# Tower matmuls for the next-to-last batch tile moved one unit earlier, and the first hidden layer's accumulation reordered

A Trainium2 kernel in raw Bass, reviewed for correctness before it was run.

## The reference

~~~python
import numpy as np
import jax
import jax.numpy as jnp
def _softmax(x, axis=-1):
    return jax.nn.softmax(x, axis=axis)
def _gelu(x):
    return jax.nn.gelu(x, approximate=True)
def _silu(x):
    return jax.nn.silu(x)
def _sigmoid(x):
    return jax.nn.sigmoid(x)
def _layernorm(x, axis=-1, eps=1e-05):
    m = jnp.mean(x, axis=axis, keepdims=True)
    v = jnp.var(x, axis=axis, keepdims=True)
    return (x - m) / jnp.sqrt(v + eps)
def _scatter_add(tgt, idx, src, axis=0):
    return tgt.at[idx].add(src)
def _segment_sum(src, seg, n):
    return jax.ops.segment_sum(src, seg, n)
kernel_name = 'mk_dlrm_tower_d1_rec_r8_a10dfa'
def setup_inputs(seed: int=0):
    np.random.seed(seed)
    _w = jnp.asarray
    def _rec_inputs():
        import jax
        import jax.numpy as jnp
        _tk = jax.random.key(seed)
        dense_ctx = jax.random.normal(jax.random.fold_in(_tk, 190), (1024, 16), jnp.float32)
        ids = jnp.stack([jax.random.randint(jax.random.fold_in(_tk, 200 + f), (1024,), 0, v, jnp.int32) for f, v in enumerate([12500, 125000, 125000, 12500, 1250, 125000, 1250, 1000, 1000, 12500, 1000, 1000, 12500, 1250, 1000, 1250, 1000, 125000, 1250, 1250, 125000, 1000, 125000, 1250, 1000, 12500, 1000, 1250, 1250, 1250, 1250, 125000])], axis=1)
        tbl_0 = 0.05 * jax.random.normal(jax.random.fold_in(_tk, 500 + 0), (12500, 32), jnp.float32)
        tbl_1 = 0.05 * jax.random.normal(jax.random.fold_in(_tk, 500 + 1), (125000, 32), jnp.float32)
        tbl_2 = 0.05 * jax.random.normal(jax.random.fold_in(_tk, 500 + 2), (125000, 32), jnp.float32)
        tbl_3 = 0.05 * jax.random.normal(jax.random.fold_in(_tk, 500 + 3), (12500, 32), jnp.float32)
        tbl_4 = 0.05 * jax.random.normal(jax.random.fold_in(_tk, 500 + 4), (1250, 32), jnp.float32)
        tbl_5 = 0.05 * jax.random.normal(jax.random.fold_in(_tk, 500 + 5), (125000, 32), jnp.float32)
        tbl_6 = 0.05 * jax.random.normal(jax.random.fold_in(_tk, 500 + 6), (1250, 32), jnp.float32)
        tbl_7 = 0.05 * jax.random.normal(jax.random.fold_in(_tk, 500 + 7), (1000, 32), jnp.float32)
        tbl_8 = 0.05 * jax.random.normal(jax.random.fold_in(_tk, 500 + 8), (1000, 32), jnp.float32)
        tbl_9 = 0.05 * jax.random.normal(jax.random.fold_in(_tk, 500 + 9), (12500, 32), jnp.float32)
        tbl_10 = 0.05 * jax.random.normal(jax.random.fold_in(_tk, 500 + 10), (1000, 32), jnp.float32)
        tbl_11 = 0.05 * jax.random.normal(jax.random.fold_in(_tk, 500 + 11), (1000, 32), jnp.float32)
        tbl_12 = 0.05 * jax.random.normal(jax.random.fold_in(_tk, 500 + 12), (12500, 32), jnp.float32)
        tbl_13 = 0.05 * jax.random.normal(jax.random.fold_in(_tk, 500 + 13), (1250, 32), jnp.float32)
        tbl_14 = 0.05 * jax.random.normal(jax.random.fold_in(_tk, 500 + 14), (1000, 32), jnp.float32)
        tbl_15 = 0.05 * jax.random.normal(jax.random.fold_in(_tk, 500 + 15), (1250, 32), jnp.float32)
        tbl_16 = 0.05 * jax.random.normal(jax.random.fold_in(_tk, 500 + 16), (1000, 32), jnp.float32)
        tbl_17 = 0.05 * jax.random.normal(jax.random.fold_in(_tk, 500 + 17), (125000, 32), jnp.float32)
        tbl_18 = 0.05 * jax.random.normal(jax.random.fold_in(_tk, 500 + 18), (1250, 32), jnp.float32)
        tbl_19 = 0.05 * jax.random.normal(jax.random.fold_in(_tk, 500 + 19), (1250, 32), jnp.float32)
        tbl_20 = 0.05 * jax.random.normal(jax.random.fold_in(_tk, 500 + 20), (125000, 32), jnp.float32)
        tbl_21 = 0.05 * jax.random.normal(jax.random.fold_in(_tk, 500 + 21), (1000, 32), jnp.float32)
        tbl_22 = 0.05 * jax.random.normal(jax.random.fold_in(_tk, 500 + 22), (125000, 32), jnp.float32)
        tbl_23 = 0.05 * jax.random.normal(jax.random.fold_in(_tk, 500 + 23), (1250, 32), jnp.float32)
        tbl_24 = 0.05 * jax.random.normal(jax.random.fold_in(_tk, 500 + 24), (1000, 32), jnp.float32)
        tbl_25 = 0.05 * jax.random.normal(jax.random.fold_in(_tk, 500 + 25), (12500, 32), jnp.float32)
        tbl_26 = 0.05 * jax.random.normal(jax.random.fold_in(_tk, 500 + 26), (1000, 32), jnp.float32)
        tbl_27 = 0.05 * jax.random.normal(jax.random.fold_in(_tk, 500 + 27), (1250, 32), jnp.float32)
        tbl_28 = 0.05 * jax.random.normal(jax.random.fold_in(_tk, 500 + 28), (1250, 32), jnp.float32)
        tbl_29 = 0.05 * jax.random.normal(jax.random.fold_in(_tk, 500 + 29), (1250, 32), jnp.float32)
        tbl_30 = 0.05 * jax.random.normal(jax.random.fold_in(_tk, 500 + 30), (1250, 32), jnp.float32)
        tbl_31 = 0.05 * jax.random.normal(jax.random.fold_in(_tk, 500 + 31), (125000, 32), jnp.float32)
        _rk = jax.random.fold_in(_tk, 7)
        W_top1 = 0.0606339 * jax.random.normal(jax.random.fold_in(_tk, 801), (272, 512), jnp.float32)
        W_top2 = 0.0441942 * jax.random.normal(jax.random.fold_in(_tk, 802), (512, 256), jnp.float32)
        W_top3 = 0.0625 * jax.random.normal(jax.random.fold_in(_tk, 803), (256, 1), jnp.float32)
        b_top1 = jnp.zeros((512,), jnp.float32)
        b_top2 = jnp.zeros((256,), jnp.float32)
        return (dense_ctx, ids, tbl_0, tbl_1, tbl_2, tbl_3, tbl_4, tbl_5, tbl_6, tbl_7, tbl_8, tbl_9, tbl_10, tbl_11, tbl_12, tbl_13, tbl_14, tbl_15, tbl_16, tbl_17, tbl_18, tbl_19, tbl_20, tbl_21, tbl_22, tbl_23, tbl_24, tbl_25, tbl_26, tbl_27, tbl_28, tbl_29, tbl_30, tbl_31, W_top1, b_top1, W_top2, b_top2, W_top3)
    dense_ctx, ids, tbl_0, tbl_1, tbl_2, tbl_3, tbl_4, tbl_5, tbl_6, tbl_7, tbl_8, tbl_9, tbl_10, tbl_11, tbl_12, tbl_13, tbl_14, tbl_15, tbl_16, tbl_17, tbl_18, tbl_19, tbl_20, tbl_21, tbl_22, tbl_23, tbl_24, tbl_25, tbl_26, tbl_27, tbl_28, tbl_29, tbl_30, tbl_31, W_top1, b_top1, W_top2, b_top2, W_top3 = _rec_inputs()
    def _L0_rec_setup():
        import jax, jax.numpy as jnp
        import numpy as np
        B, N, K = (256, 32, 32)
        CIN_SIZE = [128, 128]
        key = jax.random.key(seed)
        k1, k2, k3 = jax.random.split(key, 3)
        inputs = jax.random.normal(k1, (B, N, K), dtype=jnp.float32)
        W0 = jax.random.normal(k2, (N * N, CIN_SIZE[0]), dtype=jnp.float32) * 0.04
        W1 = jax.random.normal(k3, (N * CIN_SIZE[0], CIN_SIZE[1]), dtype=jnp.float32) * 0.02
        return {'inputs': inputs, 'W0': W0, 'W1': W1}
    _L0_rec_all = _L0_rec_setup()
    _L0_rec_in = {k: v for k, v in _L0_rec_all.items() if k in ('W0', 'W1')}
    del _L0_rec_all
    return {'dense_ctx': dense_ctx, 'ids': ids, 'tbl_0': tbl_0, 'tbl_1': tbl_1, 'tbl_2': tbl_2, 'tbl_3': tbl_3, 'tbl_4': tbl_4, 'tbl_5': tbl_5, 'tbl_6': tbl_6, 'tbl_7': tbl_7, 'tbl_8': tbl_8, 'tbl_9': tbl_9, 'tbl_10': tbl_10, 'tbl_11': tbl_11, 'tbl_12': tbl_12, 'tbl_13': tbl_13, 'tbl_14': tbl_14, 'tbl_15': tbl_15, 'tbl_16': tbl_16, 'tbl_17': tbl_17, 'tbl_18': tbl_18, 'tbl_19': tbl_19, 'tbl_20': tbl_20, 'tbl_21': tbl_21, 'tbl_22': tbl_22, 'tbl_23': tbl_23, 'tbl_24': tbl_24, 'tbl_25': tbl_25, 'tbl_26': tbl_26, 'tbl_27': tbl_27, 'tbl_28': tbl_28, 'tbl_29': tbl_29, 'tbl_30': tbl_30, 'tbl_31': tbl_31, 'W_top1': W_top1, 'b_top1': b_top1, 'W_top2': W_top2, 'b_top2': b_top2, 'W_top3': W_top3, 'L0_rec_W0': _L0_rec_in['W0'], 'L0_rec_W1': _L0_rec_in['W1']}
def reference(dense_ctx, ids, tbl_0, tbl_1, tbl_2, tbl_3, tbl_4, tbl_5, tbl_6, tbl_7, tbl_8, tbl_9, tbl_10, tbl_11, tbl_12, tbl_13, tbl_14, tbl_15, tbl_16, tbl_17, tbl_18, tbl_19, tbl_20, tbl_21, tbl_22, tbl_23, tbl_24, tbl_25, tbl_26, tbl_27, tbl_28, tbl_29, tbl_30, tbl_31, W_top1, b_top1, W_top2, b_top2, W_top3, L0_rec_W0, L0_rec_W1):
    import jax
    import jax.numpy as jnp
    def _L0_rec_ref(inputs, W0, W1):
        import jax, jax.numpy as jnp
        import numpy as np
        B, N, K = (256, 32, 32)
        CIN_SIZE = [128, 128]
        b, n, k = inputs.shape
        x = inputs
        res = []
        for W in (W0, W1):
            prev = x.shape[1]
            z = jnp.einsum('bhd,bmd->bhmd', inputs, x).reshape(b, n * prev, k)
            x = jnp.einsum('bpd,pj->bjd', z, W)
            res.append(x)
        out = jnp.sum(jnp.concatenate(res, axis=1), axis=-1)
        return out
    e = jnp.stack([tbl_0[ids[:, 0]], tbl_1[ids[:, 1]], tbl_2[ids[:, 2]], tbl_3[ids[:, 3]], tbl_4[ids[:, 4]], tbl_5[ids[:, 5]], tbl_6[ids[:, 6]], tbl_7[ids[:, 7]], tbl_8[ids[:, 8]], tbl_9[ids[:, 9]], tbl_10[ids[:, 10]], tbl_11[ids[:, 11]], tbl_12[ids[:, 12]], tbl_13[ids[:, 13]], tbl_14[ids[:, 14]], tbl_15[ids[:, 15]], tbl_16[ids[:, 16]], tbl_17[ids[:, 17]], tbl_18[ids[:, 18]], tbl_19[ids[:, 19]], tbl_20[ids[:, 20]], tbl_21[ids[:, 21]], tbl_22[ids[:, 22]], tbl_23[ids[:, 23]], tbl_24[ids[:, 24]], tbl_25[ids[:, 25]], tbl_26[ids[:, 26]], tbl_27[ids[:, 27]], tbl_28[ids[:, 28]], tbl_29[ids[:, 29]], tbl_30[ids[:, 30]], tbl_31[ids[:, 31]]], axis=1)
    z = _L0_rec_ref(e, L0_rec_W0, L0_rec_W1)
    z = z.reshape(z.shape[0], -1)
    h = jnp.concatenate([z, dense_ctx], axis=1)
    h = jnp.maximum(h @ W_top1 + b_top1, 0.0)
    h = jnp.maximum(h @ W_top2 + b_top2, 0.0)
    y = h @ W_top3
    return y
_drawn_inputs = setup_inputs
def setup_inputs(seed=0):
    import zlib
    import numpy as np
    out = dict(_drawn_inputs(seed))
    spreads = {'b_top1': (0.0, 0.1), 'b_top2': (0.0, 0.1)}
    factors = {'tbl_0': 4.61,
     'tbl_1': 4.969,
     'tbl_2': 4.815,
     'tbl_3': 5.208,
     'tbl_4': 4.885,
     'tbl_5': 4.97,
     'tbl_6': 4.971,
     'tbl_7': 5.186,
     'tbl_8': 5.024,
     'tbl_9': 4.932,
     'tbl_10': 4.631,
     'tbl_11': 5.052,
     'tbl_12': 5.215,
     'tbl_13': 4.79,
     'tbl_14': 4.898,
     'tbl_15': 4.766,
     'tbl_16': 5.259,
     'tbl_17': 5.055,
     'tbl_18': 5.463,
     'tbl_19': 5.092,
     'tbl_20': 4.78,
     'tbl_21': 4.988,
     'tbl_22': 5.023,
     'tbl_23': 5.026,
     'tbl_24': 5.037,
     'tbl_25': 4.935,
     'tbl_26': 4.587,
     'tbl_27': 5.153,
     'tbl_28': 5.121,
     'tbl_29': 5.042,
     'tbl_30': 4.735,
     'tbl_31': 4.638,
     'L0_rec_W1': 8.0}
    for name, (base, spread) in spreads.items():
        noise = np.random.default_rng([zlib.crc32(name.encode()), seed]).standard_normal(out[name].shape)
        drawn = base * np.exp(spread * noise) if base else spread * noise
        out[name] = jnp.asarray(drawn.astype(out[name].dtype))
    for name, factor in factors.items():
        out[name] = (out[name] * factor).astype(out[name].dtype)
    return out
~~~

## The kernel before

This version passed the check below.

~~~python
import concourse.bass as bass
from concourse import mybir
from contextlib import ExitStack
import itertools
F32 = mybir.dt.float32
I32 = mybir.dt.int32
ALU = mybir.AluOpType
ACT = mybir.ActivationFunctionType
P = 128
N_FIELDS = 32
DIM = 32
NQ = 4
HALF = 16
SUB = 8
PAIRS = 24
RING = 12
THIRD = 32
MORE = 16
RTC = 2 * P + MORE
RAB = HALF * HALF
ONES = 16
SLOTS = 59
Y1T = 7
def off(s):
    if s < SUB // 2:
        return SUB * (s - 1)
    return PAIRS + 4 if s == SUB // 2 else SUB * (SUB - s - 1) + s
def pair_columns():
    cols = [None] * RTC
    for p in range(4):
        f0 = SUB * p
        for s in range(1, SUB):
            for i in range(SUB - s):
                cols[32 * p + off(s) + i] = (f0 + i, f0 + i + s)
        for i in range(4):
            cols[32 * p + PAIRS + i] = (f0 + i, f0 + i)
            cols[2 * P + 4 * p + i] = (f0 + 4 + i, f0 + 4 + i)
    for X in range(2):
        for i in range(SUB):
            for k in range(SUB):
                cols[P + 64 * X + SUB * i + k] = (HALF * X + i, HALF * X + SUB + k)
    return cols
def dlrm_cin_tower(nc, dense_t, ids, bases, table, w_top1, w_dense, vec_in, w_top2, w0_cols, w0_rows, w1, out):
    F, D, L = N_FIELDS, DIM, P
    B = out.shape[0]
    ND, H1, H2 = dense_t.shape[0], w_top1.shape[2], w_top2.shape[2]
    TILES = B // P
    UNITS = 4
    UG = 8
    GROUPS = 8
    TRIOS = 3
    SLOTS_TILE = UNITS * TRIOS
    TOTAL = TILES * SLOTS_TILE
    ALL = TILES * UNITS
    C33 = F + 1
    C17 = HALF + 1
    EB = NQ * 2 * C17
    N1, N2 = H1 // P, H2 // P
    NZ = 5
    W1P = 8
    KT = 56
    ctx = ExitStack()
    with ctx:
        def sb(name, shape, dt=F32):
            return ctx.enter_context(nc.sbuf_tensor(name, shape, dt))
        def ps(name, shape):
            return ctx.enter_context(nc.psum_tensor(name, shape, F32))
        def sem(name):
            return ctx.enter_context(nc.semaphore(name))
        def view(t, at, dims):
            return bass.AP(t.tensor, t.offset + at, [list(t.ap[0])] + [list(d) for d in dims])
        ident = sb("ident", [P, P])
        idc = sb("idc", [P, TILES, P // NQ], I32)
        base = sb("base", [P, 1], I32)
        rows = sb("rows", [P, TILES, P // NQ], I32)
        sym = sb("sym", [P, RTC + RAB])
        y1w = sb("y1w", [P, Y1T, P])
        wt1 = sb("wt1", [P, 2, H1])
        wt1d = sb("wt1d", [P, H1])
        wt2 = sb("wt2", [P, N1, H2])
        dT = sb("dT", [P, B])
        vec = sb("vec", [P, N1 + 2 * N2])
        wt3 = sb("wt3", [P, N2, P])
        emb = [sb(f"emb{i}", [P, P // NQ, D]) for i in range(2)]
        eT = sb("eT", [P, 4 * GROUPS * RING])
        eblk = [sb(f"eblk{i}", [P, GROUPS, NQ, 2 * C17]) for i in range(2)]
        zP = [sb(f"zP{i}", [P, GROUPS, P]) for i in range(2)]
        zQ = [sb(f"zQ{i}", [P, GROUPS, 2, 64]) for i in range(2)]
        z3 = [sb(f"z3{i}", [P, GROUPS, THIRD]) for i in range(2)]
        TS = [sb(f"TS{i}", [P, SLOTS, P]) for i in range(2)]
        RT = sb("RT", [P, F, RTC])
        RX = sb("RX", [P, F, RAB])
        QC = sb("QC", [P, HALF, P])
        TH = sb("TH", [P, F, THIRD])
        zf = sb("zf", [P, 2, P])
        h1 = sb("h1", [P, N1, P])
        h2 = sb("h2", [P, N2, P])
        y = [sb(f"y{i}", [1, P]) for i in range(2)]
        w1s = TS[1][:, 0:F, :]
        raw = TS[0][:, 0:5, :].rearrange("p a b -> p (a b)")[:, 0:RTC + RAB]
        raw_y1 = TS[0][:, 5:5 + Y1T, :]
        C = RX[:, :, :].rearrange("p h (x l) -> p (h x) l", l=L)
        PA = [ps(f"PA{i}", [P, 512]) for i in range(2)]
        QB = [ps(f"QB{i}", [P, 512]) for i in range(2)]
        T3 = ps("T3", [P, 512])
        ET = ps("ET", [P, 512])
        WA = ps("WA", [P, 512])
        M = ps("M", [P, N1, P])
        const_s = sem("const_s")
        table_loaded = sem("table_loaded")
        ids_loaded = sem("ids_loaded")
        w0_loaded = sem("w0_loaded")
        y1_loaded = sem("y1_loaded")
        w1_loaded = [sem(f"w1_loaded{i}") for i in range(W1P)]
        tower_loaded = sem("tower_loaded")
        rows_made = sem("rows_made")
        zeroed = sem("zeroed")
        ones_set = sem("ones_set")
        tower_zero = sem("tower_zero")
        sym_made = sem("sym_made")
        y1w_made = sem("y1w_made")
        wt3_made = sem("wt3_made")
        gathered = [[sem(f"gathered{i}{j}") for j in range(UNITS)] for i in range(2)]
        rt_made = sem("rt_made")
        rx_made = sem("rx_made")
        rt_kept = sem("rt_kept")
        rx_kept = sem("rx_kept")
        own_first = [sem(f"own_first{i}") for i in range(2)]
        own_added = [sem(f"own_added{i}") for i in range(2)]
        early_first = sem("early_first")
        late_first = sem("late_first")
        added = sem("added")
        c_made = sem("c_made")
        c_kept = sem("c_kept")
        et_made = sem("et_made")
        eblk_made = sem("eblk_made")
        z_made = sem("z_made")
        p_made = sem("p_made")
        p_kept = sem("p_kept")
        q_made = sem("q_made")
        q_kept = sem("q_kept")
        t3_made = sem("t3_made")
        t3_kept = sem("t3_kept")
        t3_also = sem("t3_also")
        y2_made = sem("y2_made")
        y2_kept = sem("y2_kept")
        y1_made = sem("y1_made")
        y1_kept = sem("y1_kept")
        l1_made = sem("l1_made")
        l1_kept = sem("l1_kept")
        l1_also = sem("l1_also")
        l2_made = sem("l2_made")
        l2_kept = sem("l2_kept")
        l2_also = sem("l2_also")
        y_made = sem("y_made")
        y_kept = sem("y_kept")
        y_stored = [sem(f"y_stored{i}") for i in range(2)]
        def wait(eng, s, value):
            if value > 0:
                eng.wait_ge(s, value)
        END = TILES - 1
        CB = KT // 4
        def trio(r):
            return range(3 * r, min(3 * r + 3, GROUPS))
        ACROSS, REST, REST1 = C33, 50, 58
        def slot_of(kt):
            if kt < F:
                return kt + (kt >= HALF)
            return ACROSS + 1 + kt - F if kt < F + HALF else REST + kt - F - HALF
        Y1_SLOTS = (ONES, ACROSS, REST1, REST + 4, REST + 5, REST + 6, REST + 7)
        C_AT = SLOTS_TILE - 4
        C_TO = (0, 3, 6, 10, CB)
        L1_BANKS = (PA[0][:, 0:P], PA[1][:, 0:P], QB[0][:, 0:P], QB[1][:, 0:P])
        L2_BANKS = (T3[:, 0:P], ET[:, 0:P])
        Y2_TO = (0, 19, 38, KT)
        def early(u):
            return u + 1 if len(EARLY_AT) <= u + 1 < UNITS else None
        EARLY_AT = (8, 18)
        FREE, WITH_W1 = 2 * UG, 12
        block = ctx.enter_context(nc.Block())
        @block.sync
        def _(eng):
            eng.dma_start(idc[:, :, :], ids).then_inc(ids_loaded, 16)
            eng.dma_start(base[:, :], bases).then_inc(ids_loaded, 16)
            eng.dma_start(sym[:, :], w0_cols[0]).then_inc(w0_loaded, 16)
            eng.dma_start(raw, w0_cols[1]).then_inc(w0_loaded, 16)
            per = F // W1P
            for i in range(W1P):
                eng.dma_start(w1s[:, per * i:per * i + per, :], w1[:, per * i:per * i + per, :]).then_inc(w1_loaded[i], 16)
            eng.dma_start(y1w[:, :, :], w0_rows[0]).then_inc(y1_loaded, 16)
            eng.dma_start(raw_y1, w0_rows[1]).then_inc(y1_loaded, 16)
            eng.dma_start(wt1[:, :, :], w_top1).then_inc(tower_loaded, 16)
            eng.dma_start(wt2[:, :, :], w_top2).then_inc(tower_loaded, 16)
            eng.dma_start(vec[:, :], vec_in).then_inc(tower_loaded, 16)
            eng.wait_ge(tower_zero, 3)
            eng.dma_start(wt1d[0:ND, :], w_dense).then_inc(tower_loaded, 16)
            eng.dma_start(dT[0:ND, :], dense_t).then_inc(tower_loaded, 16)
            for k in range(TILES):
                eng.wait_ge(y_kept, k + 1)
                eng.dma_start(out[P * k:P * k + P, :].rearrange("b o -> o b"), y[k % 2][:, :]).then_inc(y_stored[k % 2], 16)
            for par in range(2):
                eng.wait_ge(y_stored[par], 16 * (TILES // 2))
        @block.gpsimd
        def _(eng):
            eng.memset(ident[:, :], 0.0).then_inc(const_s, 1)
            eng.wait_ge(const_s, 1)
            eng.affine_select(out=ident[:, :], in_=ident[:, :], compare_op=ALU.not_equal, fill=1.0,
                              base=0, pattern=[[-1, P]], channel_multiplier=1).then_inc(const_s, 1)
            def pace(n):
                if n < FREE:
                    return
                if n < FREE + WITH_W1:
                    eng.wait_ge(rt_made, SUB + 2 * (n - FREE) + 1)
                    return
                n -= FREE + WITH_W1
                u, x = divmod(n, 10) if n < 10 * UNITS else divmod(n - 2 * UNITS, UG)
                if x < 6:
                    eng.wait_ge(p_made, TRIOS * u + x // 2 + 1)
                else:
                    eng.wait_ge(t3_made, u + 1)
            eng.wait_ge(rows_made, 1)
            for k in range(TILES):
                par = k % 2
                for unit in range(UNITS):
                    wait(eng, et_made, UNITS * (k - 2) + unit + 1)
                    for g in range(UG * unit, UG * unit + UG):
                        pace(P // NQ * k + g)
                        eng.indirect_dma_start(emb[par][:, g, :], None, table,
                                               bass.IndirectOffsetOnAxis(rows[:, k, g:g + 1], 0))\
                           .then_inc(gathered[par][unit], 16)
        @block.scalar
        def _(eng):
            def copy(dst, src):
                return eng.activation(dst, src, ACT.Copy)
            def rt_copy(h):
                eng.wait_ge(rt_made, h + 1)
                copy(RT[:, h, :], PA[h % 2][:, 0:RTC]).then_inc(rt_kept, 1)
            def rx_copy(p):
                eng.wait_ge(rx_made, p + 1)
                copy(RX[:, 2 * p:2 * p + 2, :].rearrange("p h x -> p (h x)"), QB[p % 2][:, :]).then_inc(rx_kept, 1)
            def eblk_copy(u):
                if u == 0:
                    eng.wait_ge(zeroed, 5)
                    eng.wait_ge(ones_set, 4 * NQ)
                eng.wait_ge(et_made, u + 1)
                wait(eng, t3_made, u - 1)
                for v in range(NQ):
                    r = slice(DIM * v, DIM * v + DIM)
                    dst = view(eblk[u % 2][r, :, :, :], 2 * C17 * v + 1, [[EB, GROUPS], [C17, 2], [1, HALF]])
                    copy(dst, ET[r, 0:GROUPS * F].rearrange("p (g x h) -> p g x h", x=2, h=HALF)).then_inc(eblk_made, 1)
                for at, n in ((0, SUB), (SUB, RING - SUB)):
                    copy(view(eT[:, :], at, [[RING, 4 * GROUPS], [1, n]]), view(ET[:, :], 0, [[SUB, 4 * GROUPS], [1, n]])).then_inc(eblk_made, 1)
            def part_copy(t):
                k, j = divmod(t, SLOTS_TILE)
                unit, r = divmod(j, TRIOS)
                n = NQ * len(trio(r))
                b0 = 32 * unit + NQ * trio(r)[0]
                eng.wait_ge(p_made, t + 1)
                if j == 0:
                    wait(eng, y2_made, k - 1)
                    wait(eng, y1_made, k - 1)
                copy(view(TS[k % 2][:, :, :], b0, [[P, C33], [1, n]]), view(PA[t % 2][:, :], 0, [[1, C33], [C33, n]])).then_inc(p_kept, 1)
            def across_copy(u):
                k, unit = divmod(u, UNITS)
                eng.wait_ge(q_made, u + 1)
                for x in range(2):
                    copy(view(TS[k % 2][:, :, :], P * ACROSS + 32 * unit + HALF * x, [[P, C17], [1, HALF]]),
                         view(QB[x][:, :], 0, [[1, C17], [C17, HALF]])).then_inc(q_kept, 1)
            def rest_copies(u, j):
                k, unit = divmod(u, UNITS)
                b0 = 32 * unit + 8 * j
                src = T3[32 * j:32 * j + 32, :]
                eng.wait_ge(t3_made, u + 1)
                for q in range(NQ):
                    copy(view(TS[k % 2][32 * q:32 * q + 32, :, :], P * REST + b0, [[4 * P, 2], [P, 4], [1, 8]]),
                         view(src, q, [[C17, 2], [4, 4], [C33, 8]])).then_inc(t3_also if j >= 2 else t3_kept, 1)
                copy(TS[k % 2][0:32, REST1, b0:b0 + 8], view(src, ONES, [[C33, 8]])).then_inc(t3_also if j >= 2 else t3_kept, 1)
            def c_copy(q):
                eng.wait_ge(c_made, q + 1)
                bank = WA[:, :] if q % 2 else M[:, :, :].rearrange("p a b -> p (a b)")
                copy(C[:, 4 * q:4 * q + 4, :].rearrange("p a l -> p (a l)"), bank).then_inc(c_kept, 1)
            def y2_copy(k):
                eng.wait_ge(y2_made, k + 1)
                wait(eng, l1_made, k)
                copy(zf[:, 1, :], WA[:, 0:P]).then_inc(y2_kept, 1)
            def y1_copy(k):
                eng.wait_ge(y1_made, k + 1)
                wait(eng, l1_made, k)
                copy(zf[:, 0, :], M[:, 0, :]).then_inc(y1_kept, 1)
            def hidden1(k):
                eng.wait_ge(l1_made, k + 1)
                wait(eng, l2_made, k)
                for a in range(N1):
                    eng.activation(h1[:, a, :], M[:, a, :], ACT.Relu, bias=vec[:, a:a + 1]).then_inc(l1_kept, 1)
            def hidden2(k):
                eng.wait_ge(l2_made, k + 1)
                wait(eng, y_made, k)
                for a in range(N2):
                    eng.activation(h2[:, a, :], M[:, a, :], ACT.Relu, bias=vec[:, N1 + a:N1 + a + 1]).then_inc(l2_kept, 1)
            def y_copy(k):
                eng.wait_ge(y_made, k + 1)
                wait(eng, y_stored[k % 2], 16 * (k // 2))
                copy(y[k % 2][:, :], M[0:1, 0, :]).then_inc(y_kept, 1)
            eng.wait_ge(const_s, 2)
            copy(h2[:, 0, 0:1], ident[:, 0:1]).then_inc(table_loaded, 1)
            eng.wait_ge(table_loaded, 1)
            for h in range(F):
                rt_copy(h)
                if h % 2 == 1:
                    rx_copy(h // 2)
                if h in EARLY_AT:
                    eblk_copy(EARLY_AT.index(h))
            eng.wait_ge(tower_loaded, 16 * 5)
            copy(wt3[:, :, 0], vec[:, N1 + N2:]).then_inc(wt3_made, 1)
            for u in range(ALL):
                k, unit = divmod(u, UNITS)
                if early(u) is not None:
                    eblk_copy(early(u))
                if k > 0:
                    eblk_copy(u)
                    if unit == UNITS - 1:
                        y1_copy(k - 1)
                for r in range(TRIOS):
                    t = TRIOS * u + r
                    if k > 0 and r == 0:
                        across_copy(u - 1)
                        for j in range(2, NQ):
                            rest_copies(u - 1, j)
                        if unit == UNITS - 1:
                            hidden1(k - 1)
                    part_copy(t)
                    if k == 0 and r == 0 and u > 0:
                        across_copy(u - 1)
                    if k == 0 and r < 2 and u > 0:
                        for j in ((0, 1), (2, 3))[r]:
                            rest_copies(u - 1, j)
                    if C_AT <= t < SLOTS_TILE:
                        for q in range(C_TO[t - C_AT], C_TO[t - C_AT + 1]):
                            c_copy(q)
                    if k > 0 and unit == UNITS - 1 and r == TRIOS - 1:
                        hidden2(k - 1)
                if k > 0 and unit == UNITS - 2:
                    y2_copy(k - 1)
                if k > 0 and unit == UNITS - 1:
                    y_copy(k - 1)
            across_copy(ALL - 1)
            for j in range(2, NQ):
                rest_copies(ALL - 1, j)
            y1_copy(END)
            y2_copy(END)
            for c in range(0, N1, 2):
                eng.wait_ge(l1_made, END + c + 1)
                eng.activation(h1[:, c, :], L1_BANKS[c], ACT.Relu, bias=vec[:, c:c + 1]).then_inc(l1_kept, 1)
            eng.wait_ge(l2_made, END + 1)
            eng.activation(h2[:, 0, :], L2_BANKS[0], ACT.Relu, bias=vec[:, N1:N1 + 1]).then_inc(l2_kept, 1)
            y_copy(END)
        @block.vector
        def _(eng):
            def add(dst, a, b, s):
                eng.tensor_tensor(dst, a, b, ALU.add).then_inc(s, 1)
            def rt(h, col, dims):
                return view(RT[:, :, :], RTC * h + col, dims)
            def rx(X, h, c, other, by_c, by_h, by_other):
                to_c, to_other = (1, HALF) if X == 0 else (HALF, 1)
                dims = [[to_c, by_c]] + [[RAB * a + to_other * b, n] for a, b, n in zip(by_h[0::2], by_other, by_h[1::2])]
                return view(RX[:, :, :], RAB * (HALF * X + h) + to_c * c + to_other * other, dims)
            def th(c, x, dims):
                return view(TH[:, :, :], THIRD * c + x, dims)
            def apart_across(X, e, c0, cn, second, s_done):
                for s in range(1, SUB) if second else range(0, SUB):
                    n = SUB - s if s else 4
                    dst = rt(HALF * (1 - X) + c0, 32 * (2 * X + e) + (off(s) if s else PAIRS), [[RTC, cn], [1, n]])
                    h, other = (s, 0) if second else (0, s)
                    add(dst, dst, rx(X, SUB * e + h, c0, SUB * e + other, cn, (1, n), (1,)), s_done)
            def both_across(X, c0, cn, second, s_done):
                for s in range(1, SUB) if second else range(0, SUB):
                    n = SUB - s if s else 4
                    dst = rt(HALF * (1 - X) + c0, 64 * X + (off(s) if s else PAIRS), [[RTC, cn], [32, 2], [1, n]])
                    h, other = (s, 0) if second else (0, s)
                    add(dst, dst, rx(X, h, c0, other, cn, (SUB, 2, 1, n), (SUB, 1)), s_done)
            def cross_first(X, c0, cn, s_done):
                dst = rt(HALF * (1 - X) + c0, P + 64 * X, [[RTC, cn], [SUB, SUB], [1, SUB]])
                add(dst, dst, rx(X, 0, c0, SUB, cn, (1, SUB, 0, SUB), (0, 1)), s_done)
            def cross_second(X, c0, cn, s_done):
                add(view(QC[:, :, :], P * c0 + 64 * X, [[P, cn], [SUB, SUB], [1, SUB]]),
                    rt(HALF * (1 - X) + c0, P + 64 * X, [[RTC, cn], [SUB, SUB], [1, SUB]]),
                    rx(X, SUB, c0, 0, cn, (0, SUB, 1, SUB), (1, 0)), s_done)
            def own_adds(X, e, second):
                f, c = (SUB, 1) if e == 0 else (1, SUB)
                for s in range(1, SUB) if second else range(0, SUB):
                    n = SUB - s if s else 4
                    dst = rt(HALF * X + SUB * (1 - e), 32 * (2 * X + e) + (off(s) if s else PAIRS), [[RTC, SUB], [1, n]])
                    h, other = (s, 0) if second else (0, s)
                    add(dst, dst, rt(HALF * X + SUB * e + h, P + 64 * X + f * other, [[c, SUB], [RTC + f, n]]),
                        (own_added if second else own_first)[X])
            def rest_across(X):
                add(th(HALF * (1 - X), SUB * X, [[THIRD, HALF], [4, 2], [1, 4]]),
                    rt(HALF * (1 - X), 2 * P + SUB * X, [[RTC, HALF], [4, 2], [1, 4]]),
                    rx(X, 4, 0, 4, HALF, (SUB, 2, 1, 4), (SUB, 1)), added)
            def rest_own(e):
                f, c = (SUB, 1) if e == 0 else (1, SUB)
                add(th(SUB * (1 - e), 4 * e, [[HALF * THIRD + SUB, 2], [THIRD, SUB], [1, 4]]),
                    rt(SUB * (1 - e), 2 * P + 4 * e, [[HALF * RTC + SUB, 2], [RTC, SUB], [1, 4]]),
                    rt(SUB * e + 4, P + 4 * f, [[HALF * RTC + 64, 2], [c, SUB], [RTC + f, 4]]), added)
            def rest_same(X):
                eng.tensor_copy(th(HALF * X, SUB * X, [[SUB * THIRD + 4, 2], [THIRD, SUB], [1, 4]]),
                                rt(HALF * X, 2 * P + SUB * X, [[SUB * RTC + 4, 2], [RTC, SUB], [1, 4]])).then_inc(added, 1)
            def own_sums(X):
                for e in range(2):
                    own_adds(X, e, False)
                eng.wait_ge(own_first[X], 2 * SUB)
                for e in range(2):
                    own_adds(X, e, True)
            def early_sums():
                eng.wait_ge(rt_kept, HALF + SUB)
                eng.wait_ge(rx_kept, (HALF + SUB) // 2)
                both_across(0, 0, SUB, False, early_first)
                cross_first(0, 0, SUB, early_first)
                apart_across(1, 0, 0, HALF, False, early_first)
                cross_first(1, 0, HALF, late_first)
                eng.wait_ge(early_first, 2 * SUB + 1)
                both_across(0, 0, SUB, True, added)
                cross_second(0, 0, SUB, added)
                apart_across(1, 0, 0, HALF, True, added)
            def late_sums(part):
                if part == 0:
                    eng.wait_ge(rt_kept, F)
                    eng.wait_ge(rx_kept, F // 2)
                    both_across(0, SUB, SUB, False, late_first)
                    cross_first(0, SUB, SUB, late_first)
                    apart_across(1, 1, 0, HALF, False, late_first)
                    for X in range(2):
                        rest_across(X)
                        rest_own(X)
                        rest_same(X)
                if part == 1:
                    own_sums(1)
                if part == 2:
                    eng.wait_ge(late_first, 2 * SUB + 2)
                    both_across(0, SUB, SUB, True, added)
                    cross_second(0, SUB, SUB, added)
                    apart_across(1, 1, 0, HALF, True, added)
                    cross_second(1, 0, HALF, added)
            def field(a, dims):
                return view(ET[:, :], a, dims)
            def copied(a, dims):
                return view(eT[:, :], a, dims)
            def products(u, part):
                parts, sides = 4 * GROUPS, 2 * GROUPS
                within, across, rest = zP[u % 2][:, :, :], zQ[u % 2][:, :, :, :], z3[u % 2][:, :, :]
                if part == 0:
                    eng.wait_ge(eblk_made, (NQ + 2) * (u + 1))
                    wait(eng, t3_made, u - 1)
                    eng.tensor_tensor(view(within, 0, [[32, parts], [SUB, 3], [1, SUB]]), field(0, [[SUB, parts], [0, 3], [1, SUB]]),
                                      copied(1, [[RING, parts], [1, 3], [1, SUB]]), ALU.mult).then_inc(z_made, 1)
                    eng.tensor_tensor(view(within, PAIRS, [[32, parts], [4, 2], [1, 4]]), field(0, [[SUB, parts], [0, 2], [1, 4]]),
                                      copied(0, [[RING, parts], [4, 2], [1, 4]]), ALU.mult).then_inc(z_made, 1)
                if part == 1:
                    eng.tensor_tensor(view(across, 0, [[64, sides], [SUB, SUB], [1, SUB]]),
                                      field(0, [[HALF, sides], [1, SUB], [0, SUB]]),
                                      copied(RING, [[2 * RING, sides], [0, SUB], [1, SUB]]), ALU.mult).then_inc(z_made, 1)
                if part == 2:
                    eng.tensor_tensor(view(rest, 0, [[THIRD, GROUPS], [4, 4], [1, 4]]), field(4, [[F, GROUPS], [SUB, 4], [1, 4]]),
                                      copied(4, [[4 * RING, GROUPS], [RING, 4], [1, 4]]), ALU.mult).then_inc(z_made, 1)
                    eng.tensor_copy(view(rest, MORE, [[THIRD, GROUPS], [1, HALF]]), field(0, [[F, GROUPS], [1, HALF]]))\
                       .then_inc(z_made, 1)
            def rest_copies(u, part):
                k, unit = divmod(u, UNITS)
                ts = TS[k % 2]
                eng.wait_ge(t3_made, u + 1)
                if unit == 0 and part == 0:
                    wait(eng, y2_made, k - 1)
                    wait(eng, y1_made, k - 1)
                for j, q in itertools.product(range(2), range(NQ + 1)):
                    if (5 * j + q) // 4 != part:
                        continue
                    b0 = 32 * unit + 8 * j
                    src = T3[32 * j:32 * j + 32, :]
                    if q < NQ:
                        eng.tensor_copy(view(ts[32 * q:32 * q + 32, :, :], P * REST + b0, [[4 * P, 2], [P, 4], [1, 8]]),
                                        view(src, q, [[C17, 2], [4, 4], [C33, 8]])).then_inc(t3_kept, 1)
                    else:
                        eng.tensor_copy(ts[0:32, REST1, b0:b0 + 8], view(src, ONES, [[C33, 8]])).then_inc(t3_kept, 1)
            eng.wait_ge(ids_loaded, 16 * 2)
            every = view(base[:, :], 0, [[0, TILES * P // NQ]])
            eng.tensor_tensor(rows[:, :, :].rearrange("p k g -> p (k g)"), idc[:, :, :].rearrange("p k g -> p (k g)"),
                              every, ALU.add).then_inc(rows_made, 1)
            eng.wait_ge(w0_loaded, 16 * 2)
            eng.tensor_tensor(sym[:, :], sym[:, :], raw, ALU.add).then_inc(sym_made, 1)
            for part in (wt1d[:, :], dT[:, :], wt3[:, :, :]):
                eng.memset(part, 0.0).then_inc(tower_zero, 1)
            for part in (eblk[0][:, :, :, :], eblk[1][:, :, :, :], TS[0][:, REST1, :], TS[1][:, REST1, :], TH[:, :, MORE:]):
                eng.memset(part, 0.0).then_inc(zeroed, 1)
            eng.wait_ge(zeroed, 5)
            for i in range(2):
                for v in range(NQ):
                    for one in (0, C17):
                        eng.memset(eblk[i][DIM * v:DIM * v + DIM, :, v, one], 1.0).then_inc(ones_set, 1)
            eng.wait_ge(y1_loaded, 16 * 2)
            eng.tensor_tensor(y1w[:, :, :], y1w[:, :, :], raw_y1, ALU.add).then_inc(y1w_made, 1)
            for u in range(len(EARLY_AT)):
                for part in range(3):
                    products(u, part)
            eng.wait_ge(rt_kept, HALF)
            own_sums(0)
            early_sums()
            for u in range(ALL):
                if u >= UNITS:
                    for part in range(3):
                        rest_copies(u - 1, part)
                if early(u) is not None:
                    for part in range(3):
                        products(early(u), part)
                if u >= UNITS:
                    for part in range(3):
                        products(u, part)
                if u < 3:
                    late_sums(u)
            for part in range(3):
                rest_copies(ALL - 1, part)
            eng.wait_ge(tower_loaded, 16 * 5)
            eng.wait_ge(l2_made, END)
            for c in range(1, N1, 2):
                eng.wait_ge(l1_made, END + c + 1)
                eng.tensor_scalar(h1[:, c, :], L1_BANKS[c], vec[:, c:c + 1], 0.0, ALU.add, ALU.max).then_inc(l1_also, 1)
            eng.wait_ge(y_made, END)
            eng.wait_ge(l2_made, END + 2)
            eng.tensor_scalar(h2[:, 1, :], L2_BANKS[1], vec[:, N1 + 1:N1 + 2], 0.0, ALU.add, ALU.max).then_inc(l2_also, 1)
        @block.tensor
        def _(eng):
            def w0_w1(h):
                if h % (F // W1P) == 0:
                    eng.wait_ge(w1_loaded[h // (F // W1P)], 16)
                wait(eng, rt_kept, h - 1)
                eng.matmul(PA[h % 2][:, 0:RTC], w1s[:, h, :], sym[:, 0:RTC], start=True, stop=True).then_inc(rt_made, 1)
                p, x = divmod(h, 2)
                if x == 0:
                    wait(eng, rx_kept, p - 1)
                m = eng.matmul(QB[p % 2][:, RAB * x:RAB * x + RAB], w1s[:, h, :], sym[:, RTC:RTC + RAB], start=True, stop=True)
                if x == 1:
                    m.then_inc(rx_made, 1)
            def weights(q):
                bank = WA[:, :] if q % 2 else M[:, :, :].rearrange("p a b -> p (a b)")
                if q == 0:
                    eng.wait_ge(added, 4 * (SUB - 1) + 9)
                    for X in range(2):
                        eng.wait_ge(own_added[X], 2 * (SUB - 1))
                wait(eng, c_kept, q - 1)
                for x in range(4):
                    kt = 4 * q + x
                    if kt < F:
                        piece = RT[:, kt, 0:P]
                    elif kt < F + HALF:
                        piece = QC[:, kt - F, :]
                    else:
                        n = 4 * (kt - F - HALF)
                        piece = TH[:, n:n + 4, :].rearrange("p c x -> p (c x)")
                    m = eng.transpose(bank[:, P * x:P * x + P], piece, ident[:, :])
                m.then_inc(c_made, 1)
            def emb_transposes(u):
                k, unit = divmod(u, UNITS)
                eng.wait_ge(gathered[k % 2][unit], 16 * UG * (k // 2 + 1))
                wait(eng, z_made, NZ * u)
                for q in range(2):
                    g = UG * unit + NQ * q
                    t = eng.transpose(ET[:, P * q:P * q + P], emb[k % 2][:, g:g + NQ, :].rearrange("p g d -> p (g d)"), ident[:, :])
                t.then_inc(et_made, 1)
            def triples(t):
                u, r = divmod(t, TRIOS)
                if r == 0:
                    eng.wait_ge(z_made, NZ * u + 2)
                if t == 0:
                    eng.wait_ge(rt_kept, F)
                    eng.wait_ge(rx_kept, F // 2)
                wait(eng, p_kept, t - 1)
                for x, g in enumerate(trio(r)):
                    m = eng.matmul(PA[t % 2][:, NQ * C33 * x:NQ * C33 * x + NQ * C33].rearrange("p (v c) -> p v c", c=C33),
                                   zP[u % 2][:, g, :], eblk[u % 2][:, g, :, 1:], start=True, stop=True)
                m.then_inc(p_made, 1)
            def across_triples(u):
                eng.wait_ge(z_made, NZ * u + 3)
                wait(eng, q_kept, 2 * u)
                for g in range(GROUPS):
                    at = NQ * C17 * (g % 4)
                    for X in range(2):
                        m = eng.matmul(QB[g // 4][64 * X:64 * X + 64, at:at + NQ * C17].rearrange("p (v c) -> p v c", c=C17),
                                       zQ[u % 2][:, g, X, :], eblk[u % 2][:, g, :, C17 * (1 - X):C17 * (2 - X)],
                                       start=True, stop=True)
                m.then_inc(q_made, 1)
            def other_triples(u):
                eng.wait_ge(z_made, NZ * u + 5)
                wait(eng, t3_kept, 10 * u)
                wait(eng, t3_also, 10 * u)
                for x in range(2):
                    for j in range(NQ):
                        g = 2 * j + x
                        at = NQ * C33 * x
                        m = eng.matmul(T3[32 * j:32 * j + 32, at:at + NQ * C33].rearrange("p (v c) -> p v c", c=C33),
                                       z3[u % 2][:, g, :], eblk[u % 2][:, g, :, 1:], start=True, stop=True)
                m.then_inc(t3_made, 1)
            def second(k, pieces):
                if pieces[0] == 0:
                    eng.wait_ge(p_kept, SLOTS_TILE * (k + 1))
                    eng.wait_ge(c_kept, CB)
                    wait(eng, y2_kept, k)
                if pieces[-1] >= F:
                    eng.wait_ge(q_kept, 2 * UNITS * (k + 1))
                if pieces[-1] >= F + HALF:
                    eng.wait_ge(t3_kept, 10 * UNITS * (k + 1))
                    eng.wait_ge(t3_also, 10 * UNITS * (k + 1))
                for kt in pieces:
                    m = eng.matmul(WA[:, 0:P], C[:, kt, :], TS[k % 2][:, slot_of(kt), :], start=(kt == 0), stop=(kt == KT - 1))
                if pieces[-1] == KT - 1:
                    m.then_inc(y2_made, 1)
            def first(k):
                eng.wait_ge(y1w_made, 1)
                eng.wait_ge(c_kept, CB)
                eng.wait_ge(p_kept, SLOTS_TILE * (k + 1))
                eng.wait_ge(q_kept, 2 * UNITS * (k + 1))
                eng.wait_ge(t3_kept, 10 * UNITS * (k + 1))
                eng.wait_ge(t3_also, 10 * UNITS * (k + 1))
                wait(eng, y_kept, k)
                for x, slot in enumerate(Y1_SLOTS):
                    m = eng.matmul(M[:, 0, :], y1w[:, x, :], TS[k % 2][:, slot, :], start=(x == 0), stop=(x == Y1T - 1))
                m.then_inc(y1_made, 1)
            def hidden1(k):
                eng.wait_ge(y1_kept, k + 1)
                eng.wait_ge(y2_kept, k + 1)
                eng.wait_ge(tower_loaded, 16 * 5)
                for a in range(N1):
                    cols = slice(P * a, P * a + P)
                    for c in range(2):
                        eng.matmul(M[:, a, :], wt1[:, c, cols], zf[:, c, :], start=(c == 0), stop=False)
                    m = eng.matmul(M[:, a, :], wt1d[:, cols], dT[:, P * k:P * k + P], start=False, stop=True)
                m.then_inc(l1_made, 1)
            def hidden2(k):
                eng.wait_ge(l1_kept, N1 * (k + 1))
                for a in range(N2):
                    cols = slice(P * a, P * a + P)
                    for c in range(N1):
                        m = eng.matmul(M[:, a, :], wt2[:, c, cols], h1[:, c, :], start=(c == 0), stop=(c == N1 - 1))
                m.then_inc(l2_made, 1)
            def result(k):
                eng.wait_ge(l2_kept, N2 * (k + 1))
                eng.wait_ge(wt3_made, 1)
                for a in range(N2):
                    m = eng.matmul(M[:, 0, :], wt3[:, a, :], h2[:, a, :], start=(a == 0), stop=(a == N2 - 1))
                m.then_inc(y_made, 1)
            def last_tile():
                second(END, range(KT - 14))
                first(END)
                second(END, range(KT - 14, KT))
                eng.wait_ge(y1_kept, TILES)
                for a in range(N1):
                    eng.matmul(L1_BANKS[a], wt1[:, 0, P * a:P * a + P], zf[:, 0, :], start=True, stop=False)
                for a in range(N1):
                    eng.matmul(L1_BANKS[a], wt1d[:, P * a:P * a + P], dT[:, P * END:P * END + P], start=False, stop=False)
                eng.wait_ge(y2_kept, TILES)
                for a in range(N1):
                    eng.matmul(L1_BANKS[a], wt1[:, 1, P * a:P * a + P], zf[:, 1, :], start=False, stop=True).then_inc(l1_made, 1)
                for c in range(N1):
                    if c % 2 == 0:
                        eng.wait_ge(l1_kept, N1 * END + c // 2 + 1)
                    else:
                        eng.wait_ge(l1_also, c // 2 + 1)
                    for a in range(N2):
                        m = eng.matmul(L2_BANKS[a], wt2[:, c, P * a:P * a + P], h1[:, c, :], start=(c == 0), stop=(c == N1 - 1))
                        if c == N1 - 1:
                            m.then_inc(l2_made, 1)
                eng.wait_ge(l2_kept, N2 * END + 1)
                eng.matmul(M[:, 0, :], wt3[:, 0, :], h2[:, 0, :], start=True, stop=False)
                eng.wait_ge(l2_also, 1)
                eng.matmul(M[:, 0, :], wt3[:, 1, :], h2[:, 1, :], start=False, stop=True).then_inc(y_made, 1)
            eng.wait_ge(const_s, 2)
            eng.wait_ge(sym_made, 1)
            for h in range(F):
                w0_w1(h)
                if h in EARLY_AT:
                    emb_transposes(EARLY_AT.index(h))
            for u in range(ALL):
                k, unit = divmod(u, UNITS)
                if early(u) is not None:
                    emb_transposes(early(u))
                if k > 0:
                    emb_transposes(u)
                    if unit < UNITS - 1:
                        second(k - 1, range(Y2_TO[unit], Y2_TO[unit + 1]))
                    else:
                        first(k - 1)
                        hidden1(k - 1)
                for r in range(TRIOS):
                    t = TRIOS * u + r
                    triples(t)
                    if r == 1 and k > 0 and unit == UNITS - 1:
                        hidden2(k - 1)
                    if r == TRIOS - 1:
                        across_triples(u)
                        other_triples(u)
                    if C_AT <= t < SLOTS_TILE:
                        for q in range(C_TO[t - C_AT], C_TO[t - C_AT + 1]):
                            weights(q)
                if k > 0 and unit == UNITS - 1:
                    result(k - 1)
            last_tile()
def kernel(**inputs):
    import numpy as np
    import concourse.bacc as bacc
    from concourse.bass_utils import run_bass_kernel_spmd
    F = N_FIELDS
    ids = np.asarray(inputs["ids"])
    batch = ids.shape[0]
    w0 = np.asarray(inputs["L0_rec_W0"])
    n_out = w0.shape[1]
    across = [(a, HALF + b) for a in range(HALF) for b in range(HALF)]
    pairs = pair_columns() + across
    cols = np.zeros((2, len(pairs), n_out), w0.dtype)
    for n, (a, b) in enumerate(pairs):
        cols[0, n] = w0[F * a + b]
        if a != b:
            cols[1, n] = w0[F * b + a]
    where = {pair: n for n, pair in enumerate(pairs)}
    by_row = np.zeros((2, P, Y1T, n_out), w0.dtype)
    by_row[:, :, 0], by_row[:, :, 1] = cols[:, 0:P], cols[:, P:2 * P]
    by_row[:, 0:MORE, 2] = cols[:, 2 * P:2 * P + MORE]
    for c in range(HALF):
        for a in range(HALF):
            by_row[:, 32 * (c % 4) + MORE + a, 3 + c // 4] = cols[:, where[a, HALF + c]]
    tiles = ids.reshape(batch // P, 4, 2, 4, 4, F).transpose(3, 5, 0, 1, 2, 4).reshape(P, batch // P, P // NQ)
    tables = [np.asarray(inputs[f"tbl_{f}"]) for f in range(F)]
    starts = [0] + list(itertools.accumulate(len(t) for t in tables))[:F - 1]
    bases = np.tile(np.array(starts, ids.dtype), NQ).reshape(P, 1)
    vec = np.concatenate([np.asarray(inputs[n]).reshape(-1, P) for n in ("b_top1", "b_top2", "W_top3")]).T
    w_top1, w_top2, w1 = (np.asarray(inputs[n]) for n in ("W_top1", "W_top2", "L0_rec_W1"))
    by_partition = [w[:len(w) // P * P].reshape(-1, P, w.shape[1]).transpose(1, 0, 2) for w in (w_top1, w_top2, w1)]
    laid = {"dense_t": np.asarray(inputs["dense_ctx"]).T, "ids": tiles, "W_top1": by_partition[0], "vec": vec,
            "W_dense": w_top1[len(w_top1) // P * P:], "W_top2": by_partition[1], "W0_cols": cols.transpose(0, 2, 1),
            "W0_rows": by_row, "W1": by_partition[2], "bases": bases, "table": np.concatenate(tables)}
    nc = bacc.Bacc("TRN2", target_bir_lowering=False, num_devices=1)
    arrays, aps = {}, {}
    for name, value in laid.items():
        a = np.ascontiguousarray(value)
        arrays[f"in_{name}"] = a
        aps[name] = nc.dram_tensor(f"in_{name}", a.shape, mybir.dt.from_np(a.dtype), kind="ExternalInput").ap()
    out = nc.dram_tensor("out_y", (batch, 1), F32, kind="ExternalOutput").ap()
    dlrm_cin_tower(nc, aps["dense_t"], aps["ids"], aps["bases"], aps["table"], aps["W_top1"], aps["W_dense"], aps["vec"],
                   aps["W_top2"], aps["W0_cols"], aps["W0_rows"], aps["W1"], out)
    r = run_bass_kernel_spmd(nc, [arrays], core_ids=[0])
    return r.results[0]["out_y"]
~~~

## The change

The change shortens the tail of the kernel. While the last batch tile is in progress, the previous tile's second-layer sums, first-layer sums and first hidden layer now finish in unit 2, and its second hidden layer opens unit 3. In every call, `hidden1` now accumulates the dense and `zf[:, 1, :]` terms first. It starts at column block 1, so the PE has work to do while the ScalarE is still copying `y1` out of block 0 of `M`.

~~~diff
--- before.py
+++ after.py
@@ -171,9 +171,9 @@
         C_AT = SLOTS_TILE - 4
         C_TO = (0, 3, 6, 10, CB)
         L1_BANKS = (PA[0][:, 0:P], PA[1][:, 0:P], QB[0][:, 0:P], QB[1][:, 0:P])
         L2_BANKS = (T3[:, 0:P], ET[:, 0:P])
-        Y2_TO = (0, 19, 38, KT)
+        Y2_TO, Y2_LAST = (0, 19, 38, KT), (0, 23, 46, KT)
         def early(u):
             return u + 1 if len(EARLY_AT) <= u + 1 < UNITS else None
         EARLY_AT = (8, 18)
         FREE, WITH_W1 = 2 * UG, 12
@@ -317,17 +317,22 @@
                 if early(u) is not None:
                     eblk_copy(early(u))
                 if k > 0:
                     eblk_copy(u)
-                    if unit == UNITS - 1:
+                    if k == END and unit == UNITS - 2:
+                        y2_copy(k - 1)
+                        y1_copy(k - 1)
+                    if k == END and unit == UNITS - 1:
+                        hidden2(k - 1)
+                    if k < END and unit == UNITS - 1:
                         y1_copy(k - 1)
                 for r in range(TRIOS):
                     t = TRIOS * u + r
                     if k > 0 and r == 0:
                         across_copy(u - 1)
                         for j in range(2, NQ):
                             rest_copies(u - 1, j)
-                        if unit == UNITS - 1:
+                        if k < END and unit == UNITS - 1:
                             hidden1(k - 1)
                     part_copy(t)
                     if k == 0 and r == 0 and u > 0:
                         across_copy(u - 1)
@@ -336,11 +341,13 @@
                             rest_copies(u - 1, j)
                     if C_AT <= t < SLOTS_TILE:
                         for q in range(C_TO[t - C_AT], C_TO[t - C_AT + 1]):
                             c_copy(q)
-                    if k > 0 and unit == UNITS - 1 and r == TRIOS - 1:
+                    if 0 < k < END and unit == UNITS - 1 and r == TRIOS - 1:
                         hidden2(k - 1)
-                if k > 0 and unit == UNITS - 2:
+                    if k == END and unit == UNITS - 2 and r == 1:
+                        hidden1(k - 1)
+                if 0 < k < END and unit == UNITS - 2:
                     y2_copy(k - 1)
                 if k > 0 and unit == UNITS - 1:
                     y_copy(k - 1)
             across_copy(ALL - 1)
@@ -623,16 +630,17 @@
                 for x, slot in enumerate(Y1_SLOTS):
                     m = eng.matmul(M[:, 0, :], y1w[:, x, :], TS[k % 2][:, slot, :], start=(x == 0), stop=(x == Y1T - 1))
                 m.then_inc(y1_made, 1)
             def hidden1(k):
-                eng.wait_ge(y1_kept, k + 1)
                 eng.wait_ge(y2_kept, k + 1)
                 eng.wait_ge(tower_loaded, 16 * 5)
-                for a in range(N1):
+                for a in (1, 2, 3, 0):
                     cols = slice(P * a, P * a + P)
-                    for c in range(2):
-                        eng.matmul(M[:, a, :], wt1[:, c, cols], zf[:, c, :], start=(c == 0), stop=False)
-                    m = eng.matmul(M[:, a, :], wt1d[:, cols], dT[:, P * k:P * k + P], start=False, stop=True)
+                    eng.matmul(M[:, a, :], wt1d[:, cols], dT[:, P * k:P * k + P], start=True, stop=False)
+                    eng.matmul(M[:, a, :], wt1[:, 1, cols], zf[:, 1, :], start=False, stop=False)
+                    if a == 1:
+                        eng.wait_ge(y1_kept, k + 1)
+                    m = eng.matmul(M[:, a, :], wt1[:, 0, cols], zf[:, 0, :], start=False, stop=True)
                 m.then_inc(l1_made, 1)
             def hidden2(k):
                 eng.wait_ge(l1_kept, N1 * (k + 1))
                 for a in range(N2):
@@ -682,17 +690,20 @@
                 if early(u) is not None:
                     emb_transposes(early(u))
                 if k > 0:
                     emb_transposes(u)
+                    y2_to = Y2_TO if k < END else Y2_LAST
                     if unit < UNITS - 1:
-                        second(k - 1, range(Y2_TO[unit], Y2_TO[unit + 1]))
-                    else:
+                        second(k - 1, range(y2_to[unit], y2_to[unit + 1]))
+                    if unit == (UNITS - 1 if k < END else UNITS - 2):
                         first(k - 1)
                         hidden1(k - 1)
+                    if k == END and unit == UNITS - 1:
+                        hidden2(k - 1)
                 for r in range(TRIOS):
                     t = TRIOS * u + r
                     triples(t)
-                    if r == 1 and k > 0 and unit == UNITS - 1:
+                    if r == 1 and 0 < k < END and unit == UNITS - 1:
                         hidden2(k - 1)
                     if r == TRIOS - 1:
                         across_triples(u)
                         other_triples(u)
~~~

## The check

The check is the build for the chip, then a run in the instruction-level simulator with its race detector on. The run must end, and the outputs must be finite and agree with the reference within bounds. The ways it can end:

A. it passes
B. a data race: two accesses to the same memory (SBUF, PSUM or DRAM) that nothing orders, a PSUM bank conflict among them
C. a semaphore race: a wait that different increments can meet, or an increment or clear that is not ordered with a wait and can change what the wait sees
D. deadlock or hang: instructions wait on each other for ever, whether the build finds the cycle, the simulator stops, or the run times out
E. NaN or inf turns up in an output or on the way
F. wrong values: finite, but they differ from the reference by more than the check allows
G. a read of memory that was never written or still holds another tile's data, or an access out of bounds
H. the build refuses the kernel: no space, an operand or instruction that the hardware rules do not allow, or a check of the builder such as low-precision accumulation
I. the chip stops the program with an error

## The review, before the run

Sizes: `B`=1024, `TILES`=8, `END`=7, `UNITS`=4, `TRIOS`=3, `ALL`=32. The last tile covers u=28..31 and carries the tower of tile 6.

**PSUM bank `M` in `hidden1` (least trusted).** `M = ps("M", [P, N1, P])` holds 4×128 fp32 per partition, exactly 2 KiB. All four blocks `M[:, a, :]` therefore share one bank.
- `first(k)` writes `M[:, 0, :]` and raises `y1_made`. The ScalarE then runs `copy(zf[:, 0, :], M[:, 0, :]).then_inc(y1_kept, 1)`.
- The old `hidden1` waited on both `y1_kept` and `y2_kept` before its first write to `M`.
- The new one waits only on `y2_kept` and `tower_loaded`. It then issues two matmuls into `M[:, 1, :]`, and only then reaches `if a == 1: eng.wait_ge(y1_kept, k + 1)`.

`y2_kept` does not order those two writes against `y1_copy`:
- For k<END, `y2_copy(k-1)` ends unit 2 and `y1_copy(k-1)` comes in unit 3. At u=7, `y2_kept >= 1` can already hold when `first(0)` ends. The PE runs straight into `M[:, 1, :]` just as `y1_made` releases the ScalarE read of `M[:, 0, :]`.
- For k=END, the ScalarE runs `y2_copy` and then `y1_copy`, so `y2_kept` rises before the `y1` read.

The addresses are disjoint, but bank and partitions are the same. The Trainium skill's page on PSUM says a TensorE write and a ScalarE read in one bank and quadrant collide even at disjoint columns, and that they must be guarded by bank. Starting at a=1 avoids the address overlap only.

The rest of the kernel keeps to the bank rule. `L1_BANKS` and `L2_BANKS` are separate banks. `c_copy` alternates `WA` and `M`. The ScalarE and VectorE split `T3` by quadrant. `products` waits for all ScalarE reads of `ET`.

**Values in `M`.** `start=True` on block 1 clears bits, not data, so `y1` survives. Each block's group of three matmuls closes before the next opens. Block 0 is overwritten last, after `y1_kept`. The new addition order is harmless.

**Counts, last tile.**
- `second(6, …)` takes pieces 0–22, 23–45 and 46–55. That is all 56, once each, with start at 0 and stop at 55. The waits `p_kept>=84`, `q_kept>=56` and `t3_kept, t3_also>=280` are met by work up to u=28.
- `first(6)` in u=30 waits `y_kept>=6`, from `y_copy(5)` at u=27.
- ScalarE in u=30: `eblk_copy(30)` needs `et_made>=31`, issued before `second`. Then come `y2_copy(6)` and `y1_copy(6)`, which need only PE work that does not depend on later ScalarE work.
- `hidden1(6)` on the ScalarE follows `part_copy(91)`. It needs `l1_made>=7`, which the PE issues before `triples(90)`.
- In u=31 the PE's `hidden2(6)` needs `l1_kept>=28`, done in u=30. The ScalarE's `hidden2(6)` then needs `l2_made>=7`. `result(6)` needs `l2_kept>=14`. No cycle.

**Buffer reuse.** `zf` is rewritten for tile 7 after `l1_made>=7`. The tail's `h1` writes follow `l2_made>=7` on both engines. `TS[0]` is not rewritten after tile 6. `TS[1]` is still guarded by `y2_made` and `y1_made`. `M[:, 0, :]` in `first(6)` waits for the previous `y_copy`. `wt1d` and `dT` are zeroed, loaded and covered by `tower_loaded`.

**Build, shapes, semaphores.** No new tensors or operand shapes appear, and each semaphore keeps its incrementing engine.

The remaining doubt is whether the detector judges PSUM by bank or only by bytes. By bank, the `M[:, 1, :]` writes and the `M[:, 0, :]` read are unordered.

Chances: A 16%, B 77%, C 1%, D 2%, E 0.5%, F 1%, G 1%, H 0.5%, I 1%.

Forecast: B

## The result

The version failed with a data race.

~~~text
PsumBankConflict: PSUM bank conflict (core 0): Activation READ(M) and the earlier PE WRITE(M) both use PSUM bank 7, partitions 0-31, and nothing orders them: the earlier instruction is PE instruction #425 and engine Activation is only synchronized with PE instructions through #423. Two engines may not access one 2048-byte PSUM bank within the same 32-partition quadrant at the same time, reads included and whether or not their bytes overlap (here partitions 0-127 on PE and 0-127 on Activation): the bank is one single-ported RAM per partition and the hardware does not arbitrate. On trn2 the NEFF runs to completion and NRT reports TRAINIUM_NC_ERROR_TYPE_PSUM_COLLISION (NRT_EXEC_COMPLETED_WITH_ERR, code 1004), a colliding read can return corrupted data and a colliding Activation or DVE write is mostly dropped; measured for every pairing of a PE write, an Activation read or write and a DVE read or write in one block, clean across quadrants and across banks. Order the two with a semaphore wait, or put them on different banks. (neuron-cc's scheduler fences such pairs, in a pass concourse does not run; Tile serializes the accesses to each PSUM bank.)
Prior Instruction I-3757 :  PE Matmult out=[dt.float32@M_set+128:[[512, 128], [1, 128]]] in=[dt.float32@zf_set+128:[[256, 128], [1, 128]], dt.float32@wt1_set+640:[[1024, 128], [1, 128]]] start_tensor_calc=False stop_tensor_calc=False tile_size=(128, 128) tile_position=(0, 0) 
Current Instruction I-1496 : ACT Activation wait:S[y1_made]>=1 out=[dt.float32@zf_set:[[256, 128], [1, 128]]] in=[dt.float32@M_set:[[512, 128], [1, 128]], 0, 1, 0] func=ActivationFunctionType.Copy  update:S[y1_kept]++1
~~~

## The repair

A later version passed the same check. Against the failing version:

~~~diff
--- before.py
+++ after.py
@@ -631,15 +631,14 @@
                     m = eng.matmul(M[:, 0, :], y1w[:, x, :], TS[k % 2][:, slot, :], start=(x == 0), stop=(x == Y1T - 1))
                 m.then_inc(y1_made, 1)
             def hidden1(k):
+                eng.wait_ge(y1_kept, k + 1)
                 eng.wait_ge(y2_kept, k + 1)
                 eng.wait_ge(tower_loaded, 16 * 5)
-                for a in (1, 2, 3, 0):
+                for a in range(N1):
                     cols = slice(P * a, P * a + P)
-                    eng.matmul(M[:, a, :], wt1d[:, cols], dT[:, P * k:P * k + P], start=True, stop=False)
-                    eng.matmul(M[:, a, :], wt1[:, 1, cols], zf[:, 1, :], start=False, stop=False)
-                    if a == 1:
-                        eng.wait_ge(y1_kept, k + 1)
-                    m = eng.matmul(M[:, a, :], wt1[:, 0, cols], zf[:, 0, :], start=False, stop=True)
+                    for c in range(2):
+                        eng.matmul(M[:, a, :], wt1[:, c, cols], zf[:, c, :], start=(c == 0), stop=False)
+                    m = eng.matmul(M[:, a, :], wt1d[:, cols], dT[:, P * k:P * k + P], start=False, stop=True)
                 m.then_inc(l1_made, 1)
             def hidden2(k):
                 eng.wait_ge(l1_kept, N1 * (k + 1))
~~~

## Why

**The fault.** `M = ps("M", [P, N1, P])` is 4 blocks of 128 fp32 per partition, which is 2048 bytes and so one whole PSUM bank. It is the eighth bank-sized PSUM tensor allocated, which fits the message's bank 7. `first(k)` leaves the y1 sums in `M[:, 0, :]`, and the ScalarE evacuates them with `copy(zf[:, 0, :], M[:, 0, :]).then_inc(y1_kept, 1)`. Until that copy ends, the PE may not touch any block of `M`.

In the changed `hidden1`, the wait on `y1_kept` stands inside the loop, under `if a == 1:`, after two matmuls have already been issued into `M[:, 1, :]`:
- the `wt1d` matmul with `start=True`;
- the `wt1[:, 1, cols]` matmul.

Two waits stand ahead of them. `tower_loaded` concerns only loads. `y2_kept >= k + 1` is raised by `y2_copy(k)`, which the ScalarE runs before `y1_copy(k)` for every k that `hidden1` serves (0 to 6), so it says nothing about the later read.

**The tool's message.** The two instructions can be identified from their operands.
- The PE write goes to `M_set+128`, so a=1. It reads `zf_set+128`, so c=1, and `wt1_set+640`, which is 512 + 128, so c=1 and a=1. This is the second of the two early matmuls.
- The ScalarE read waits for `y1_made>=1`. `y1_copy(k)` waits for k+1, so this is `y1_copy(0)`, which runs in u=7.

Both engines use all 128 partitions. The copy's latest link to the PE at this point is `y1_made`, raised by the last matmul of `first(0)`. "Synchronized … through #423" fits that matmul, with the two early ones as #424 and #425. This numbering is an inference.

In the simulated order the PE write came before the read, and the two touch disjoint columns of `M`, so the values need not have been wrong in that run. Nothing fixes that order.

**The repair.** The restored first line of `hidden1`, `eng.wait_ge(y1_kept, k + 1)`, is the cure. The increment sits on the copy itself, so every PE write to `M` in `hidden1(k)` now comes after the read has finished. This orders the two accesses; it does not merely quiet the detector.

The repair also restores `for a in range(N1)` and the old accumulation order, with dense last. Neither bears on the conflict. With the wait at the top, the order `(1, 2, 3, 0)` would also write `M` only after the read (not run).

The rest of the change stays in the passing version: `Y2_LAST`, the move of `first` and `hidden1` into unit 2 of the last tile, and the moves of `hidden2`. Those parts did not cause the failure.

**Not settled.** Only the first conflict is reported. `hidden1` is called for k=0 to 6, and each call has the same two unguarded matmuls, but no run shows the later ones. Keeping the overlap by sending the early partial sums to a bank the ScalarE is not reading is not run either.

## On a chip

It can do harm on a chip: the Trainium skill's page on PSUM says that a TensorE write and a ScalarE read meeting in one bank and quadrant, even at disjoint columns, raise `PSUM_COLLISION` (status 1004) and mostly return wrong data to the reader, which here could put bad y1 sums into `zf[:, 0, :]`. Whether the two would really overlap in time depends on chip timing that nothing shown measures.

## The review in hindsight

The review was right, on the pair of accesses that the tool then reported, and it also picked out u=7. The deciding step was to size `M` as "exactly 2 KiB" and conclude that "All four blocks `M[:, a, :]` therefore share one bank". It then asked what each remaining wait proved. It saw that `y2_kept` is raised before the y1 read both when k<END and at k=END, so moving the `y1_kept` wait below two matmuls left them unordered.

It also saw that starting at a=1 "avoids the address overlap only". Its one stated doubt, whether the detector judges by bank or by bytes, was answered by the message: "whether or not their bytes overlap". Its counts for the rescheduled last tile agree with the repaired version, which keeps that schedule and passes.

## What to carry to other kernels

When a wait is moved later so that an engine can start early, list every access that now precedes it and find another wait that covers each one; a semaphore raised earlier in the other engine's program proves nothing about a later read. For PSUM, make that list by 2 KiB bank and 32-partition quadrant, not by slice: choosing a different column block of one bank does not separate a PE write from a ScalarE read. Work meant to overlap an evacuation needs a bank, or at least a 32-partition quadrant of the bank, that the reader is not using.
